# A change to a kernel

A Trainium2 kernel in raw Bass. Each change is traced through the code before it is run; then its result is given, and at the end why.

## The inputs

From the reference program:

~~~python
kernel_name = 'mk_hybrid_d1_jaxref_r8_a42d21'
~~~

The reference program's inputs, by name, type and shape:

~~~text
L0_attn_a_u: float32 [16, 256, 128]
L0_attn_a_W_in: float32 [548, 128]
L0_attn_a_conv_w: float32 [288, 1, 4]
L0_attn_a_conv_b: float32 [288]
L0_attn_a_dt_bias: float32 [4]
L0_attn_a_A_log: float32 [4]
L0_attn_a_D: float32 [4]
L0_attn_a_norm_w: float32 [256]
L0_attn_a_W_out: float32 [128, 256]
L0_attn_b_Win: float32 [512, 128]
L0_attn_b_A_log: float32 [256, 16]
L0_attn_b_WB: float32 [16, 128]
L0_attn_b_WC: float32 [16, 128]
L0_attn_b_Wdt: float32 [256, 128]
L0_attn_b_bdt: float32 [256]
L0_attn_b_dt_bias: float32 [256]
L0_attn_b_gamma: float32 [256]
L0_attn_b_beta: float32 [256]
L0_attn_b_Wout: float32 [128, 256]
L0_ffn_wqkv: float32 [2, 128, 1536]
L0_ffn_q_scale: float32 [2, 64]
L0_ffn_k_scale: float32 [2, 64]
L0_ffn_wo: float32 [2, 512, 128]
L0_ffn_ln_g: float32 [2, 128]
L0_ffn_ln_b: float32 [2, 128]
L0_ffn_w1: float32 [2, 128, 682]
L0_ffn_b1: float32 [2, 682]
L0_ffn_w2: float32 [2, 341, 128]
L0_ffn_b2: float32 [2, 128]
~~~

## The kernel

This version passes the check below. Parts that the changes do not touch are left out, as marked.

~~~python
import numpy as np
import concourse.bass as bass
from concourse import mybir
from contextlib import ExitStack
D, SEQ, BATCH = 128, 256, 16
NT = 2 * SEQ
PAIRS = BATCH // 2
NTOK = BATCH * SEQ
HEADS, DH, WINDOW, DEPTH = 8, 64, 64, 2
INNER = HEADS * DH
HID = 341
HID_TILES = [(0, 128), (128, 128), (256, HID - 256)]
DI = 256
NS = 16
SSD_HEADS = 4
CONV = 4
MASKED = -1e30
QK_SCALE = 8.0
SS_SCALE = 2.0 ** 32
SS_FLOOR = 2.0 ** -63
LN_UNSCALE = 16 * float(np.log(2.0))
NORM_CLIP = 1e12
EPS = 1e-5
def layout(sizes):
    at, out = 0, {}
    for name, n in sizes:
        out[name] = (at, n)
        at += n
    return out, at
FIRST, N_FIRST = layout([
# ... lines 31 to 33 left out
LAYER = [("wqkv", 3 * INNER), ("wo", 4 * 128), ("w1", 2 * HID), ("w2", 3 * 128),
         ("b1", 6), ("b2", 1), ("lg", 1), ("lb", 1), ("qks", 4 * DH)]
REST, N_REST = layout(
# ... lines 37 to 40 left out
BF, N_BF = layout([("ident16", 128), ("band", 384), ("causal", 384), ("sel", 32 * 128)])
def program(nc, x_in, first_in, rest_in, bf_in, out):
    f32, bf16 = mybir.dt.float32, mybir.dt.bfloat16
    ACT, ALU, AX = mybir.ActivationFunctionType, mybir.AluOpType, mybir.AxisListType
    ctx = ExitStack()
    with ctx:
        def sb(name, shape, dt=f32):
            return ctx.enter_context(nc.sbuf_tensor(name, shape, dt))
        def sem(name):
            return ctx.enter_context(nc.semaphore(name))
        X = sb("X", [128, NTOK])
# ... lines 52 to 54 left out
        def F(name, a=0, b=None, p=128):
            at, n = FIRST[name]
            return first[0:p, at + a:at + (n if b is None else b)]
        def W(name, a=0, b=None, p0=0, p=128):
            at, n = REST[name]
            return rest[p0:p, at + a:at + (n if b is None else b)]
        def T16(name, a=0, b=None, p=128):
            at, n = BF[name]
            return tabs16[0:p, at + a:at + (n if b is None else b)]
        ARENA = 24832
        arena = sb("arena", [128, ARENA])
        used = {}
        def shared(phase, shape):
            at = used.get(phase, 0)
            n = int(np.prod(shape[1:]))
            used[phase] = at + n
            assert used[phase] <= ARENA
            a = arena[0:shape[0], at:at + n]
            if len(shape) == 3:
                a = a.rearrange("p (a b) -> p a b", a=shape[1])
            if len(shape) == 4:
                a = a.rearrange("p (a b c) -> p a b c", a=shape[1], b=shape[2])
            return a
        psum = ctx.enter_context(nc.psum_tensor("psum", [128, 8, 512], f32))
        bank = [psum[:, k, :] for k in range(8)]
        STAT = bank[7]
        XC = sb("XC", [128, NT])
        CEN = sb("CEN", [128, NT])
        LSQ = sb("LSQ", [128, NT])
        LLOG = sb("LLOG", [128, NT])
        LRS = sb("LRS", [128, NT])
        ln_in = sem("ln_in")
        ln_mean = sem("ln_mean")
        ln_cen = sem("ln_cen")
# ... lines 89 to 92 left out
        ln_out = sem("ln_out")
        def ln_pe(pe, n, src):
            pe.wait_ge(ln_in, n + 1)
            nc.tensor.matmul(STAT, F("mean128"), src, start=True, stop=True).then_inc(ln_mean, 1)
            pe.wait_ge(ln_sq, n + 1)
            nc.tensor.matmul(STAT, F("mean128"), LSQ[:, :], start=True, stop=True).then_inc(ln_var, 1)
        def ln_act(act, n):
            act.wait_ge(ln_cen, n + 1)
            nc.scalar.activation(LSQ[:, :], CEN[:, :], ACT.Square).then_inc(ln_sq, 1)
            act.wait_ge(ln_var, n + 1)
            nc.scalar.activation(LLOG[:, :], STAT, ACT.Ln, bias=eps_col[:, :]).then_inc(ln_log, 1)
            act.wait_ge(ln_log, n + 1)
            nc.scalar.activation(LRS[:, :], LLOG[:, :], ACT.Exp, scale=-0.5).then_inc(ln_rs, 1)
        def ln_dve(dve, n, src, dst):
            dve.wait_ge(ln_mean, n + 1)
            nc.vector.tensor_tensor(CEN[:, :], src, STAT, ALU.subtract).then_inc(ln_cen, 1)
            dve.wait_ge(ln_rs, n + 1)
            dve.wait_ge(ln_cen, n + 1)
            nc.vector.tensor_tensor(dst, pair(CEN), pair(LRS), ALU.mult).then_inc(ln_out, 1)
        def pair(t):
            return t[:, :].rearrange("p (b t) -> p b t", b=2)
        eps_col = sb("eps_col", [128, 1])
# ... lines 115 to 132 left out
        XN = sb("XN", [128, 2, SEQ + CONV - 1])
        ZS = shared("ssd", [128, 2, NT])
        XA = shared("ssd", [128, 2, NT])
        BA = shared("ssd", [NS, NT])
        CA = shared("ssd", [NS, NT])
        sp = sb("sp", [128, 10, 16])
        adt = sb("adt", [128, 16])
        AM = sb("AM", [128, 2, 3, 128])
        LM = shared("ssd", [128, 2, 384])
        MM = shared("ssd", [128, 2, 384])
        XT = shared("ssd", [128, 4, DI])
        Y = shared("ssd", [128, 2, NT])
        YS = shared("ssd", [128, 2, NT])
# ... lines 146 to 169 left out
        SLOTS = DEPTH * PAIRS
        R = shared("layers", [128, 2, NT])
        QKT = [shared("layers", [128, 8, NT]) for _ in range(2)]
        VT = [shared("layers", [128, 4, INNER]) for _ in range(2)]
        OT = [shared("layers", [128, 4, NT]) for _ in range(2)]
        HA = sb("HA", [128, NT])
        HF = sb("HF", [128, NT])
        HN = sb("HN", [128, NT])
        SQ = shared("layers", [128, 2, INNER])
        CQ = shared("layers", [128, 2, INNER])
        SQN = shared("layers", [128, 2, INNER])
        QK = shared("layers", [128, 2, 2 * INNER])
        SS = sb("SS", [128, 2, 16])
        SL = sb("SL", [128, 2, 16])
        SR = sb("SR", [128, 2, 16])
        SC = sb("SC", [128, 2, 16])
        NB = sb("NB", [128, 2, 2])
        LS = sb("LS", [128, 2, 2])
        RC = sb("RC", [128, 2, 2])
        P = sb("P", [128, 2, 384])
        PT = shared("layers", [128, 2, 384])
        GE = shared("layers", [128, 3, NT])
        S_BANK, P_BANK, O_BANK, D_BANK = (0, 1), (2, 3), 4, (5, 6)
# ... lines 193 to 210 left out
        f_r2 = sem("f_r2")
# ... lines 212 to 225 left out
        f_qkt = sem("f_qkt")
        class Norm:
            def __init__(self, tag):
                (self.ready, self.mean, self.cen, self.sq, self.var, self.log, self.rs, self.out) = (
                    sem(f"{tag}_{x}") for x in ("ready", "mean", "cen", "sq", "var", "log", "rs", "out"))
        inner, outer = Norm("fi"), Norm("fo")
        used["mamba"] = used["ssd"]
        XI = shared("mamba", [128, 2, NT])
        SPB = shared("mamba", [128, 4, 2, NT])
        U = shared("mamba", [128, 2, NT])
        LD = shared("mamba", [128, 2, NT])
        BR = shared("mamba", [32, 2, NT])
        BS = sb("BS", [96, NT], bf16)
        RG = shared("mamba", [128, 2, NT])
        AB = shared("mamba", [128, 2, NT])
        WU = SPB[:, 0, :, :]
        VB = SPB[:, 1, :, :]
        HS = SPB[:, 2, :, :]
        PC = SPB[:, 3, :, :]
# ... lines 245 to 275 left out
        LN_A, LN_M = 0, PAIRS
        class Slot:
            def __init__(self, eng, ph, i, j):
                self.eng, self.ph, self.i, self.j = eng, ph, i, j
                self.stream, self.layer = j % 2, j % 4 // 2
            def wait(self, semaphore, per, n, slot=0):
                const = per * (SLOTS * self.ph + self.j + slot) + n
                if isinstance(self.i, int):
                    if 4 * per * self.i + const > 0:
                        self.eng.wait_ge(semaphore, 4 * per * self.i + const)
                else:
                    assert const > 0
                    self.eng.wait_ge(semaphore, self.i * (4 * per) + const)
            def pair(self, slot):
                m = self.j + slot
                return self.i * 2 + (2 * (m // 4) + m % 2)
            def wait_pair(self, semaphore, slot):
                m = self.j + slot
                const = PAIRS * self.ph + 2 * (m // 4) + m % 2 + 1
                self.eng.wait_ge(semaphore, self.i * 2 + const)
            def turns(self):
                return self.j % 4 in (3, 0)
        def passes(eng, ph, slot):
            slot(Slot(eng, ph, 0, -1), attention=False, post=False, pre=True)
            slot(Slot(eng, ph, 0, 0), attention=True, post=False, pre=True)
            with eng.Fori(0, SLOTS // 4 - 1) as i:
                for j in range(1, 5):
                    slot(Slot(eng, ph, i, j), attention=True, post=True, pre=True)
            for j in range(1, 4):
                slot(Slot(eng, ph, SLOTS // 4 - 1, j), attention=True, post=True, pre=j < 3)
            slot(Slot(eng, ph, SLOTS // 4, 0), attention=False, post=True, pre=False)
        @block.sync
        def _(sp_):
            sp_.dma_start(first[:, :], first_in).then_inc(in_first, 16)
            sp_.dma_start(X[:, :], x_in).then_inc(in_x, 16)
            sp_.dma_start(tabs16[:, :], bf_in).then_inc(in_first, 16)
            sp_.dma_start(rest[:, :], rest_in).then_inc(in_rest, 16)
            with sp_.Fori(0, PAIRS) as i:
                sp_.wait_ge(f_x, i + (PAIRS + 1))
                sp_.dma_start(out[:, bass.ds(i * NT, NT)], X[:, bass.ds(i * NT, NT)]).then_inc(out_done, 16)
            sp_.wait_ge(out_done, 16 * PAIRS)
# ... lines 317 to 343 left out
            def layers_pool(ph):
                passes(pool, ph, pool_slot)
# ... lines 346 to 358 left out
        def _(pe):
# ... lines 360 to 391 left out
                def segsum(q):
                    seg = bank[q % 2]
                    pe.wait_ge(a_am, i * 8 + (q + 1))
                    if q >= 2:
                        pe.wait_ge(a_lm, i * 8 + (q - 1))
                    mm(seg[:, 0:384], T16("ident16"), T16("causal"), start=True, stop=False)
                    mm(seg[:, 0:128], AM[:, q % 2, 0, :], F("le"), start=False, stop=False)
                    mm(seg[:, 128:256], AM[:, q % 2, 0, :], F("ones"), start=False, stop=False)
                    mm(seg[:, 128:256], AM[:, q % 2, 2, :], F("le"), start=False, stop=False)
                    mm(seg[:, 256:384], AM[:, q % 2, 1, :], F("le"), start=False, stop=True).then_inc(a_seg, 1)
                def head_out(q):
                    b, h = divmod(q, SSD_HEADS)
                    pe.wait_ge(a_mm, i * 8 + (q + 1))
                    y = bank[2 + h // 2][64 * (h % 2):64 * (h % 2) + 64, :]
                    xh = XT[:, :, DH * h:DH * h + DH]
                    mm(y[:, SEQ * b:SEQ * b + SEQ], xh[:, 2 * b, :], MM[:, q % 2, 0:256], start=True, stop=False)
                    mm(y[:, SEQ * b + 128:SEQ * b + SEQ], xh[:, 2 * b + 1, :], MM[:, q % 2, 256:384],
                       start=False, stop=True).then_inc(a_y, 1)
# ... lines 410 to 438 left out
            def scores(k, u):
                h, b = u % HEADS, u // HEADS
                k.wait(f_exp, 16, u - 1)
                k.wait(f_qkt, 4, 2 * b + 2)
                s, rows = bank[S_BANK[u % 2]], slice(64 * (h % 2), 64 * (h % 2) + 64)
                q, key = QKT[k.stream][rows, h // 2, :], QKT[k.stream][rows, 4 + h // 2, :]
                mm(s[:, 0:384], T16("ident16"), T16("band"), start=True, stop=False)
                mm(s[:, 0:192], q[:, SEQ * b + 128:SEQ * b + 256], key[:, SEQ * b + 64:SEQ * b + 256],
                   start=False, stop=False)
                mm(s[:, 256:384], q[:, SEQ * b:SEQ * b + 128], key[:, SEQ * b:SEQ * b + 128],
                   start=False, stop=True).then_inc(f_sim, 1)
            def flip(k, u):
                k.wait(f_p, 16, u + 1)
                k.wait(f_ptd if u % 2 else f_pta, 8, u // 2)
                for c in range(3):
                    last = nc.tensor.transpose(bank[P_BANK[u % 2]][:, 128 * c:128 * c + 128],
                                               P[:, u % 2, 128 * c:128 * c + 128], F("ident"))
                last.then_inc(f_ptp, 1)
            def weigh(k, u):
                h, b = u % HEADS, u // HEADS
                k.wait(f_ptd if u % 2 else f_pta, 8, u // 2 + 1)
                if u % 2 == 0:
                    k.wait(f_oe, 8, u // 2)
                if h == 0:
                    k.wait(f_v, 4, 2 * b + 2)
                o = bank[O_BANK][64 * (h % 2):64 * (h % 2) + 64, :]
                value = VT[k.stream][:, :, DH * h:DH * h + DH]
                mm(o[:, 128:256], value[:, 2 * b + 1, :], PT[:, u % 2, 128:256], start=True, stop=False)
                mm(o[:, 128:256], value[:, 2 * b, :], PT[:, u % 2, 0:128], start=False, stop=True)
                mm(o[:, 0:128], value[:, 2 * b, :], PT[:, u % 2, 256:384], start=True, stop=True).then_inc(f_pv, 1)
            def out_projection(k):
                l = (k.j - 1) % 4 // 2
                k.wait(f_oe, 8, 8, slot=-1)
                for j in range(4):
                    last = mm(STAT, W(f"wo{l}", 128 * j, 128 * j + 128), OT[(k.j - 1) % 2][:, j, :],
                              start=j == 0, stop=j == 3)
                last.then_inc(f_at, 1)
            def inner_mean(k):
                k.wait(inner.ready, 1, 1, slot=-1)
                mm(STAT, F("mean128"), HF[:, :], start=True, stop=True).then_inc(inner.mean, 1)
            def inner_var(k):
                k.wait(inner.sq, 1, 1, slot=-1)
                mm(STAT, F("mean128"), LSQ[:, :], start=True, stop=True).then_inc(inner.var, 1)
            GATE_BANK = (D_BANK[0], D_BANK[1], 7)
            def gate_half(k):
                l = (k.j - 1) % 4 // 2
                k.wait(inner.out, 1, 1, slot=-1)
                for m, (at, size) in enumerate(HID_TILES):
                    mm(bank[GATE_BANK[m]][0:size, :], W(f"w1{l}", HID + at, HID + at + size), HN[:, :],
                       start=True, stop=True).then_inc(f_g, 1)
            def other_half(k):
                l = (k.j - 1) % 4 // 2
                for m, (at, size) in enumerate(HID_TILES):
                    k.wait(f_ge, 3, m + 1, slot=-1)
                    mm(bank[GATE_BANK[m]][0:size, :], W(f"w1{l}", at, at + size), HN[:, :],
                       start=True, stop=True).then_inc(f_a, 1)
            def down_projection(k, m):
                l = (k.j - 1) % 4 // 2
                size = HID_TILES[m][1]
                k.wait(f_ga, 3, m + 1, slot=-1)
                last = mm(bank[D_BANK[0]], W(f"w2{l}", 128 * m, 128 * m + 128, p=size), GE[0:size, m, :],
                          start=m == 0, stop=m == 2)
                if m == 2:
                    last.then_inc(f_ff, 1)
            def outer_mean(k):
                k.wait_pair(outer.ready, 1)
                k.wait(f_r2, 1, 1, slot=-1)
                mm(bank[D_BANK[0]], F("mean128"), XC[:, :], start=True, stop=True).then_inc(outer.mean, 1)
            def outer_var(k):
                k.wait_pair(outer.sq, 1)
                mm(bank[D_BANK[0]], F("mean128"), LSQ[:, :], start=True, stop=True).then_inc(outer.var, 1)
            def project(k, tt):
                l = (k.j + 1) % 4 // 2
                if tt == 0:
                    k.wait(f_h, 1, 1, slot=1)
                elif tt == 1:
                    k.wait(f_prod, 4, 1, slot=1)
                else:
                    k.wait(f_qkt, 4, tt - 1, slot=1)
                x = HA[:, 128 * tt:128 * tt + 128]
                for part in range(2):
                    last = mm(bank[D_BANK[part]], x, W(f"wqkv{l}", INNER * part, INNER * part + INNER), start=True, stop=True)
                last.then_inc(f_pj, 1)
                k.wait(f_v, 4, tt, slot=1)
                mm(STAT, x, W(f"wqkv{l}", 2 * INNER, 3 * INNER), start=True, stop=True).then_inc(f_vp, 1)
            def to_features(k, tt):
                k.wait(f_qk, 4, tt + 1, slot=1)
                if tt < 3:
                    k.wait(f_prod, 4, tt + 2, slot=1)
                else:
                    k.wait(f_qkt, 4, 3, slot=1)
                for c in range(8):
                    last = nc.tensor.transpose(bank[D_BANK[c // 4]][:, 128 * (c % 4):128 * (c % 4) + 128],
                                               QK[:, tt % 2, 128 * c:128 * c + 128], F("ident"))
                last.then_inc(f_xp, 1)
            def pe_dense(k, h, post, pre):
                if post:
                    {0: lambda: out_projection(k), 2: lambda: inner_mean(k), 4: lambda: inner_var(k),
                     6: lambda: gate_half(k), 8: lambda: other_half(k), 10: lambda: down_projection(k, 0),
                     11: lambda: down_projection(k, 1), 12: lambda: down_projection(k, 2)}.get(h, lambda: None)()
                if pre and k.turns():
                    {14: lambda: outer_mean(k), 16: lambda: outer_var(k)}.get(h, lambda: None)()
                if pre:
                    {18: lambda: project(k, 0), 20: lambda: project(k, 1), 23: lambda: to_features(k, 0),
                     24: lambda: project(k, 2), 26: lambda: to_features(k, 1), 27: lambda: project(k, 3),
                     29: lambda: to_features(k, 2), 31: lambda: to_features(k, 3)}.get(h, lambda: None)()
            def pe_slot(k, attention, post, pre):
                if attention:
                    scores(k, 0)
                for u in range(16):
                    if attention and u < 15:
                        scores(k, u + 1)
                    pe_dense(k, 2 * u, post, pre)
                    if attention:
                        flip(k, u)
                    pe_dense(k, 2 * u + 1, post, pre)
                    if attention and u >= 1:
                        weigh(k, u - 1)
                if attention:
                    weigh(k, 15)
            def layers_pe(ph):
                passes(pe, ph, pe_slot)
            layers_pe(0)
            with pe.Fori(0, PAIRS) as i:
                ln_pe(pe, i + LN_M, XC[:, :])
                pe.wait_ge(ln_out, i + (LN_M + 1))
                for k in range(2):
                    mm(bank[k][:, :], W("b_wdt", 128 * k, 128 * k + 128), HN[:, :], start=True, stop=True).then_inc(m_pr, 1)
                for k in range(4):
                    mm(bank[2 + k][:, :], W("b_win", 128 * k, 128 * k + 128), HN[:, :], start=True, stop=True).then_inc(m_pr, 1)
                mm(bank[6][0:32, :], W("b_wbc"), HN[:, :], start=True, stop=True).then_inc(m_pr, 1)
                pe.wait_ge(m_bs, i * 3 + 3)
                pe.wait_ge(m_bd, i * 2 + 2)
                pe.wait_ge(m_ev, i * 4 + 4)
                pe.wait_ge(m_u, i + 1)
                def spread(s):
                    if s >= 3:
                        pe.wait_ge(m_pc, i * 32 + (2 * s - 4))
                    mm(spread_bank[s % 3][0][:, :], T16("sel", 128 * s, 128 * s + 128, p=96), BS[:, :], start=True, stop=True)
                    mm(spread_bank[s % 3][1][:, :], T16("sel", 128 * (NS + s), 128 * (NS + s) + 128, p=96), BS[:, :],
                       start=True, stop=True).then_inc(m_bc, 1)
# ... lines 580 to 601 left out
        def _(act):
            A = nc.scalar.activation
            EXP_LN = "natural_log_exp_and_others"
# ... lines 605 to 608 left out
            with act.Fori(0, PAIRS) as i:
# ... lines 610 to 627 left out
                for q in range(8):
                    act.wait_ge(a_seg, i * 8 + (q + 1))
                    if q >= 2:
                        act.wait_ge(a_mm, i * 8 + (q - 1))
                    A(LM[:, q % 2, :], bank[q % 2][:, 0:384], ACT.Exp).then_inc(a_lm, 1)
                for k in range(2):
                    act.wait_ge(a_yg, i * 2 + (k + 1))
                    A(YS[:, k, :], Y[:, k, :], ACT.Square).then_inc(a_ysq, 1)
                act.wait_ge(a_ms, i + 1)
                A(LLOG[:, :], STAT, ACT.Ln, bias=eps_col[:, :]).then_inc(a_log, 1)
                act.wait_ge(a_log, i + 1)
                A(LRS[:, :], LLOG[:, :], ACT.Exp, scale=-0.5).then_inc(a_rs, 1)
            act.wait_ge(pre_b, 1)
            def exponentials(k, u):
                k.wait(f_nb, 16, u + 1)
                k.wait(f_ptp, 16, u - 1)
                s = bank[S_BANK[u % 2]]
                A(P[:, u % 2, 64:256], s[:, 0:192], ACT.Exp, bias=NB[:, u % 2, 0:1], accum_out=LS[:, u % 2, 0:1])
                A(P[:, u % 2, 256:384], s[:, 256:384], ACT.Exp, bias=NB[:, u % 2, 1:2],
                  accum_out=LS[:, u % 2, 1:2]).then_inc(f_exp, 1)
            def flipped_act(k, u):
                k.wait(f_ptp, 16, u + 1)
                k.wait(f_pv, 16, u - 1)
                A(PT[:, 0, :], bank[P_BANK[0]][:, 0:384], ACT.Copy).then_inc(f_pta, 1)
            def output(k, n):
                b, j = divmod(n, 4)
                k.wait(f_pv, 16, 2 * n + 2)
                A(OT[k.stream][:, j, SEQ * b:SEQ * b + SEQ], bank[O_BANK][:, 0:256], ACT.Copy).then_inc(f_oe, 1)
            def square_centred(k, norm, wait):
                wait(norm.cen)
                A(LSQ[:, :], CEN[:, :], ACT.Square).then_inc(norm.sq, 1)
            def inverse_root(k, norm, wait, src):
                wait(norm.var)
                A(LLOG[:, :], src, ACT.Ln, bias=eps_col[:, :]).then_inc(norm.log, 1)
                wait(norm.log)
                A(LRS[:, :], LLOG[:, :], ACT.Exp, scale=-0.5).then_inc(norm.rs, 1)
            def gelus(k):
                l = (k.j - 1) % 4 // 2
                for m, (at, size) in enumerate(HID_TILES):
                    k.wait(f_g, 3, m + 1, slot=-1)
                    A(GE[0:size, m, :], bank[(D_BANK[0], D_BANK[1], 7)[m]][0:size, :], ACT.Gelu,
                      bias=b1f[0:size, l, 3 + m:4 + m]).then_inc(f_ge, 1)
                nc.scalar.preload_act_table_set(EXP_LN)
            def squares(k, tt):
                k.wait(f_pj, 4, tt + 1, slot=1)
                k.wait(f_ss, 4, tt, slot=1)
                A(SQ[:, :, :], qk_bank, ACT.Square).then_inc(f_sq, 1)
            def values(k, tt):
                k.wait(f_vp, 4, tt + 1, slot=1)
                A(VT[(k.j + 1) % 2][:, tt, :], STAT, ACT.Copy).then_inc(f_v, 1)
            def norms(k, tt):
                k.wait(f_ss, 4, tt + 1, slot=1)
                A(SL[:, tt % 2, :], SS[:, tt % 2, :], ACT.Ln, bias=floor_col[:, :], scale=SS_SCALE).then_inc(f_sl, 1)
                k.wait(f_sl, 4, tt + 1, slot=1)
                A(SR[:, tt % 2, :], SL[:, tt % 2, :], ACT.Exp, bias=unscale_col[:, :], scale=-0.5).then_inc(f_sr, 1)
            def features(k, tt):
                k.wait(f_xp, 4, tt + 1, slot=1)
                A(QKT[(k.j + 1) % 2][:, :, 128 * tt:128 * tt + 128], qk_bank.rearrange("p a (c t) -> p (a c) t", t=128),
                  ACT.Copy).then_inc(f_qkt, 1)
            def act_dense(k, h, post, pre):
                if post:
                    inner_at = lambda s: k.wait(s, 1, 1, slot=-1)
                    {3: lambda: square_centred(k, inner, inner_at), 5: lambda: inverse_root(k, inner, inner_at, STAT),
                     7: lambda: gelus(k)}.get(h, lambda: None)()
                if pre and k.turns():
                    outer_at = lambda s: k.wait_pair(s, 1)
                    {15: lambda: square_centred(k, outer, outer_at),
                     17: lambda: inverse_root(k, outer, outer_at, bank[D_BANK[0]])}.get(h, lambda: None)()
                if pre:
                    {19: lambda: (squares(k, 0), values(k, 0)), 20: lambda: norms(k, 0),
                     21: lambda: (squares(k, 1), values(k, 1)), 22: lambda: norms(k, 1), 24: lambda: features(k, 0),
                     25: lambda: (squares(k, 2), values(k, 2)), 26: lambda: norms(k, 2), 27: lambda: features(k, 1),
                     28: lambda: (squares(k, 3), values(k, 3)), 29: lambda: norms(k, 3), 30: lambda: features(k, 2),
                     31: lambda: features(k, 3)}.get(h, lambda: None)()
            def act_slot(k, attention, post, pre):
                if attention:
                    exponentials(k, 0)
                for u in range(16):
                    if attention and u < 15:
                        exponentials(k, u + 1)
                    act_dense(k, 2 * u, post, pre)
                    if attention and u % 2 == 0:
                        flipped_act(k, u)
                        if u >= 2:
                            output(k, u // 2 - 1)
                    act_dense(k, 2 * u + 1, post, pre)
                if attention:
                    output(k, 7)
            def layers_act(ph):
                nc.scalar.preload_act_table_set(EXP_LN)
                passes(act, ph, act_slot)
            layers_act(0)
            with act.Fori(0, PAIRS) as i:
                nc.scalar.preload_act_table_set(EXP_LN)
                ln_act(act, i + LN_M)
                for k in range(2):
                    act.wait_ge(m_pr, i * 7 + (k + 1))
                    A(SPB[:, 0, k, :], bank[k][:, :], ACT.Abs, bias=dt_bias_b[:, k:k + 1]).then_inc(m_a1, 1)
                act.wait_ge(m_a1, i * 2 + 2)
                A(SPB[:, 1, :, :], SPB[:, 0, :, :], ACT.Exp, scale=-1.0).then_inc(m_a2, 1)
                act.wait_ge(m_d, i * 8 + 1)
                A(SPB[:, 3, :, :], SPB[:, 2, :, :], ACT.Ln).then_inc(m_a3, 1)
                for k in range(2):
                    act.wait_ge(m_pr, i * 7 + (k + 3))
# ... lines 732 to 738 left out
                act.wait_ge(m_d, i * 8 + 8)
                A(LD[:, :, :], SPB[:, 3, :, :], ACT.Ln).then_inc(m_ld, 1)
                for k in range(2):
                    act.wait_ge(m_pr, i * 7 + (k + 5))
# ... lines 743 to 764 left out
        def _(dve):
            v = nc.vector
            TT, TS, STT = v.tensor_tensor, v.tensor_scalar, v.scalar_tensor_tensor
# ... lines 768 to 852 left out
            TS(sg_bias[:, :], W("b_alog"), -1.0, float(np.log(2.0)), ALU.mult, ALU.add)
            TS(th_bias[:, :], W("b_alog"), -0.5, float(0.5 * np.log(2.0)), ALU.mult, ALU.add).then_inc(pre_b, 1)
            dve.wait_ge(pre_b, 1)
            dve.wait_ge(a_x, PAIRS)
            def shifted(src, dst, done):
                v.tensor_copy(dst[0:64, :], src[0:64, :])
                v.tensor_copy(dst[64:128, :].rearrange("p (b t) -> p b t", b=2)[:, :, 1:],
                              src[64:128, :].rearrange("p (b t) -> p b t", b=2)[:, :, 0:SEQ - 1]).then_inc(done, 1)
            def maxima(k, u):
                k.wait(f_sim, 16, u + 1)
                k.wait(f_exp, 16, u - 1)
                v.reduce_max(NB[:, u % 2, :], bank[S_BANK[u % 2]][:, 0:384].rearrange("p (k s) -> p k s", k=2), AX.X,
                             negate=True).then_inc(f_nb, 1)
            def probabilities(k, u):
                k.wait(f_exp, 16, u + 1)
                v.reciprocal(RC[:, u % 2, :], LS[:, u % 2, :]).then_inc(f_rc, 1)
                k.wait(f_rc, 16, u + 1)
                TS(P[:, u % 2, 64:256], P[:, u % 2, 64:256], RC[:, u % 2, 0:1], None, ALU.mult)
                TS(P[:, u % 2, 256:384], P[:, u % 2, 256:384], RC[:, u % 2, 1:2], None, ALU.mult).then_inc(f_p, 1)
            def flipped_dve(k, u):
                k.wait(f_ptp, 16, u + 1)
                k.wait(f_pv, 16, u - 1)
                v.tensor_copy(PT[:, 1, :], bank[P_BANK[1]][:, 0:384]).then_inc(f_ptd, 1)
            def after_attention(k):
                s = (k.j - 1) % 2
                k.wait(f_at, 1, 1, slot=-1)
                TT(R[:, s, :], R[:, s, :], STAT, ALU.add).then_inc(f_r1, 1)
                k.wait(f_r1, 1, 1, slot=-1)
                shifted(R[:, s, :], HF, inner.ready)
            def centre(src, mean, norm, wait):
                wait(norm.mean)
                TT(CEN[:, :], src, mean, ALU.subtract).then_inc(norm.cen, 1)
            def normalise(dst, norm, wait):
                wait(norm.rs)
                wait(norm.cen)
                TT(dst, CEN[:, :], LRS[:, :], ALU.mult).then_inc(norm.out, 1)
            def gated(k):
                l = (k.j - 1) % 4 // 2
                for m, (at, size) in enumerate(HID_TILES):
                    k.wait(f_a, 3, m + 1, slot=-1)
                    STT(GE[0:size, m, :], bank[(D_BANK[0], D_BANK[1], 7)[m]][0:size, :], b1f[0:size, l, m:m + 1],
                        GE[0:size, m, :], ALU.add, ALU.mult).then_inc(f_ga, 1)
            def after_feed_forward(k, pre):
                s, l = (k.j - 1) % 2, (k.j - 1) % 4 // 2
                k.wait(f_ff, 1, 1, slot=-1)
                STT(R[:, s, :], bank[D_BANK[0]], W(f"b2{l}"), R[:, s, :], ALU.add, ALU.add).then_inc(f_r2, 1)
                k.wait(f_r2, 1, 1, slot=-1)
                if l == DEPTH - 1:
                    xs = X[:, bass.ds(k.pair(-1) * NT, NT)]
                    TT(xs, xs, R[:, s, :], ALU.add).then_inc(f_x, 1)
                elif pre:
                    shifted(R[:, s, :], HA, f_h)
            def next_pair(k, post):
                v.tensor_copy(XC[:, :], X[:, bass.ds(k.pair(1) * NT, NT)]).then_inc(outer.ready, 1)
            def begin_pair(k, post):
                s = (k.j + 1) % 2
                if post:
                    k.wait_pair(f_x, -1)
                normalise(R[:, s, :], outer, lambda x: k.wait_pair(x, 1))
                k.wait_pair(outer.out, 1)
                shifted(R[:, s, :], HA, f_h)
            def products(k, tt):
                l = (k.j + 1) % 4 // 2
                k.wait(f_sq, 4, tt + 1, slot=1)
                k.wait(f_rope, 4, tt, slot=1)
                x = qk_bank.rearrange("p a (h r d) -> p a h r d", h=HEADS, r=2)
                cos = tab[:, l, tt % 2, 0:2, :].unsqueeze(2).to_broadcast([128, 2, HEADS, DH])
                TT(CQ[:, :, :].rearrange("p a (h d) -> p a h d", h=HEADS), qk_bank.rearrange("p a (h d) -> p a h d", h=HEADS),
                   cos, ALU.mult)
                y = SQN[:, :, :].rearrange("p a (h r d) -> p a h r d", h=HEADS, r=2)
                for r in range(2):
                    sin = tab[:, l, tt % 2, 2:4, 32 * r:32 * r + 32].unsqueeze(2).to_broadcast([128, 2, HEADS, 32])
                    last = TT(y[:, :, :, r, :], x[:, :, :, 1 - r, :], sin, ALU.mult)
                last.then_inc(f_prod, 1)
            def sums(k, tt):
                k.wait(f_sq, 4, tt + 1, slot=1)
                v.reduce_sum(SS[:, tt % 2, :], SQ[:, :, :].rearrange("p a (h d) -> p (a h) d", d=DH), AX.X).then_inc(f_ss, 1)
            def clipped(k, tt):
                k.wait(f_sr, 4, tt + 1, slot=1)
                k.wait(f_qk, 4, tt - 1, slot=1)
                TS(SC[:, tt % 2, :], SR[:, tt % 2, :], NORM_CLIP, None, ALU.min).then_inc(f_sc, 1)
            def dve_dense(k, h, post, pre):
                if post:
                    inner_at = lambda s: k.wait(s, 1, 1, slot=-1)
                    {1: lambda: after_attention(k), 3: lambda: centre(HF[:, :], STAT, inner, inner_at),
                     5: lambda: normalise(HN[:, :], inner, inner_at), 9: lambda: gated(k),
                     13: lambda: after_feed_forward(k, pre)}.get(h, lambda: None)()
                if pre and k.turns():
                    outer_at = lambda s: k.wait_pair(s, 1)
                    {12: lambda: next_pair(k, post), 15: lambda: centre(XC[:, :], bank[D_BANK[0]], outer, outer_at),
                     17: lambda: begin_pair(k, post)}.get(h, lambda: None)()
                if pre:
                    {19: lambda: (sums(k, 0), products(k, 0)), 20: lambda: clipped(k, 0),
                     21: lambda: (sums(k, 1), products(k, 1)), 22: lambda: clipped(k, 1),
                     25: lambda: (sums(k, 2), products(k, 2)), 26: lambda: clipped(k, 2),
                     28: lambda: (sums(k, 3), products(k, 3)), 29: lambda: clipped(k, 3)}.get(h, lambda: None)()
            def dve_slot(k, attention, post, pre):
                if attention:
                    maxima(k, 0)
                    probabilities(k, 0)
                for u in range(16):
                    if attention and u < 15:
                        maxima(k, u + 1)
                    dve_dense(k, 2 * u, post, pre)
                    if attention and u < 15:
                        probabilities(k, u + 1)
                    dve_dense(k, 2 * u + 1, post, pre)
                    if attention and u % 2:
                        flipped_dve(k, u)
            def layers_dve(ph):
                passes(dve, ph, dve_slot)
            layers_dve(0)
            dve.wait_ge(f_x, PAIRS)
            with dve.Fori(0, PAIRS) as i:
                xs = X[:, bass.ds(i * NT, NT)]
                v.tensor_copy(XC[:, :], xs).then_inc(ln_in, 1)
                dve.wait_ge(ln_in, i + (LN_M + 1))
                ln_dve(dve, i + LN_M, XC[:, :], pair(HN))
# ... lines 971 to 1000 left out
                def times_b(k):
                    if k % 2 == 0:
                        dve.wait_ge(m_bc, i * 16 + (k // 2 + 1))
                    dve.wait_ge(m_wu, i * 32 + (k + 1))
                    if k >= 2:
                        dve.wait_ge(m_hs, i * 64 + (2 * k - 2))
                    TT(VB[:, k % 2, :], WU[:, k % 2, :], spread_bank[k // 2 % 3][0][:, :], ALU.mult).then_inc(m_vb, 1)
                def states(k):
                    dve.wait_ge(m_vb, i * 32 + (k + 1))
                    dve.wait_ge(m_ab, i * 32 + (k + 1))
                    if k >= 2:
                        dve.wait_ge(m_pc, i * 32 + (k - 1))
                    for b in range(2):
                        cols = slice(SEQ * b, SEQ * b + SEQ)
                        v.tensor_tensor_scan(HS[:, k % 2, cols], AB[:, k % 2, cols], VB[:, k % 2, cols], 0.0,
                                             ALU.mult, ALU.add).then_inc(m_hs, 1)
                def times_c(k):
                    dve.wait_ge(m_hs, i * 64 + (2 * k + 2))
                    if k >= 2:
                        dve.wait_ge(m_acc, i * 32 + (k - 1))
                    TT(PC[:, k % 2, :], HS[:, k % 2, :], spread_bank[k // 2 % 3][1][:, :], ALU.mult).then_inc(m_pc, 1)
# ... lines 1022 to 1058 left out
    scale = base[None, :] ** ((t.astype(np.float64) - SEQ // 2) / (WINDOW // 2))[:, None]
    cos, sin = np.cos(freqs), np.sin(freqs)
    def halves(a, sign):
        return np.concatenate([sign * a, a], 1)
# ... lines 1063 to 1081 left out
def pack(sizes, total, parts, dtype):
    out = np.zeros((128, total), dtype)
    for name, (at, n) in sizes.items():
        a = parts[name]
        out[:a.shape[0], at:at + n] = a
    return out
def kernel(**inputs):
# ... lines 1089 to 1094 left out
    A = {k[10:]: a for k, a in g.items() if k.startswith("L0_attn_a_")}
    B = {k[10:]: a for k, a in g.items() if k.startswith("L0_attn_b_")}
    L = {k[7:]: a for k, a in g.items() if k.startswith("L0_ffn_")}
    def cols(a, n):
        return a.reshape(n, 128, -1).transpose(1, 0, 2).reshape(128, -1)
    f.update({
        "a_win": A["W_in"].T, "a_convw": np.tile(A["conv_w"][:, 0, :].T.reshape(1, -1), (128, 1)),
        "a_convb": cols(A["conv_b"][:256, None], 2), "a_convb_bc": A["conv_b"][256:].reshape(2, NS).T,
        "a_dtb": np.tile(A["dt_bias"][None, :], (128, 4)), "a_alog": np.tile(A["A_log"][None, :], (128, 4)),
        "a_d": cols(np.repeat(A["D"], DH)[:, None], 2), "a_normw": cols(A["norm_w"][:, None], 2),
        "a_wout": cols(A["W_out"].T, 2)})
    for l in range(DEPTH):
# ... lines 1107 to 1111 left out
        r.update({
# ... lines 1113 to 1115 left out
            f"qks{l}": np.tile(np.concatenate([qs, ks, np.roll(qs, DH // 2), np.roll(ks, DH // 2)])[None, :], (128, 1))})
# ... lines 1117 to 1123 left out
    args = [nc.dram_tensor(f"in_{k}", a.shape, mybir.dt.from_np(a.dtype), kind="ExternalInput").ap()
            for k, a in arrays.items()]
    out = nc.dram_tensor("out", (D, NTOK), mybir.dt.float32, kind="ExternalOutput").ap()
# ... lines 1127 to 1130 left out
~~~

## The check

Each version is built for the chip and then run in the instruction-level simulator with its race detector on. The run must end, and the outputs must be finite and agree with the reference within bounds. A version can fail by a data race, a semaphore race, a deadlock, NaN or inf, wrong values, a read of memory that it has not written, or a refusal by the build. The simulator fills memory that was never written with NaN and refuses most reads of bytes that still belong to an earlier tile.

## Change 1, to the kernel above

~~~diff
--- before.py
+++ after.py
@@ -81,8 +81,9 @@
         XC = sb("XC", [128, NT])
         CEN = sb("CEN", [128, NT])
         LSQ = sb("LSQ", [128, NT])
-        LLOG = sb("LLOG", [128, NT])
-        LRS = sb("LRS", [128, NT])
+        LLOG = LRS = LSQ
+        CEN2 = sb("CEN2", [128, NT])
+        LSQ2 = sb("LSQ2", [128, NT])
         ln_in = sem("ln_in")
         ln_mean = sem("ln_mean")
         ln_cen = sem("ln_cen")
@@ -480,9 +481,12 @@
                 k.wait(inner.sq, 1, 1, slot=-1)
                 mm(STAT, F("mean128"), LSQ[:, :], start=True, stop=True).then_inc(inner.var, 1)
             GATE_BANK = (D_BANK[0], D_BANK[1], 7)
-            def gate_half(k):
+            def gate_half(k, pre):
                 l = (k.j - 1) % 4 // 2
                 k.wait(inner.out, 1, 1, slot=-1)
+                k.wait(f_qkt, 4, 4)
+                if pre and k.turns():
+                    k.wait_pair(outer.log, 1)
                 for m, (at, size) in enumerate(HID_TILES):
                     mm(bank[GATE_BANK[m]][0:size, :], W(f"w1{l}", HID + at, HID + at + size), HN[:, :],
                        start=True, stop=True).then_inc(f_g, 1)
@@ -502,11 +506,11 @@
                     last.then_inc(f_ff, 1)
             def outer_mean(k):
                 k.wait_pair(outer.ready, 1)
-                k.wait(f_r2, 1, 1, slot=-1)
+                k.wait(f_qkt, 4, 4)
                 mm(bank[D_BANK[0]], F("mean128"), XC[:, :], start=True, stop=True).then_inc(outer.mean, 1)
             def outer_var(k):
                 k.wait_pair(outer.sq, 1)
-                mm(bank[D_BANK[0]], F("mean128"), LSQ[:, :], start=True, stop=True).then_inc(outer.var, 1)
+                mm(bank[D_BANK[0]], F("mean128"), LSQ2[:, :], start=True, stop=True).then_inc(outer.var, 1)
             def project(k, tt):
                 l = (k.j + 1) % 4 // 2
                 if tt == 0:
@@ -532,22 +536,33 @@
                                                QK[:, tt % 2, 128 * c:128 * c + 128], F("ident"))
                 last.then_inc(f_xp, 1)
             def pe_dense(k, h, post, pre):
-                if post:
-                    {0: lambda: out_projection(k), 2: lambda: inner_mean(k), 4: lambda: inner_var(k),
-                     6: lambda: gate_half(k), 8: lambda: other_half(k), 10: lambda: down_projection(k, 0),
-                     11: lambda: down_projection(k, 1), 12: lambda: down_projection(k, 2)}.get(h, lambda: None)()
-                if pre and k.turns():
-                    {14: lambda: outer_mean(k), 16: lambda: outer_var(k)}.get(h, lambda: None)()
-                if pre:
-                    {18: lambda: project(k, 0), 20: lambda: project(k, 1), 23: lambda: to_features(k, 0),
-                     24: lambda: project(k, 2), 26: lambda: to_features(k, 1), 27: lambda: project(k, 3),
-                     29: lambda: to_features(k, 2), 31: lambda: to_features(k, 3)}.get(h, lambda: None)()
+                if h == 0 and post:
+                    out_projection(k)
+                elif h == 1 and pre and k.turns():
+                    outer_mean(k)
+                elif h == 3 and post:
+                    inner_mean(k)
+                elif h == 5 and pre and k.turns():
+                    outer_var(k)
+                elif h == 6 and post:
+                    inner_var(k)
+                elif h == 9 and post:
+                    gate_half(k, pre)
+                elif h == 12 and post:
+                    other_half(k)
+                elif h in (14, 15, 16) and post:
+                    down_projection(k, h - 14)
+                elif h in (19, 21, 25, 28) and pre:
+                    project(k, (19, 21, 25, 28).index(h))
+                elif h in (23, 26, 30, 31) and pre:
+                    to_features(k, (23, 26, 30, 31).index(h))
             def pe_slot(k, attention, post, pre):
                 if attention:
                     scores(k, 0)
+                    scores(k, 1)
                 for u in range(16):
-                    if attention and u < 15:
-                        scores(k, u + 1)
+                    if attention and u < 14:
+                        scores(k, u + 2)
                     pe_dense(k, 2 * u, post, pre)
                     if attention:
                         flip(k, u)
@@ -653,14 +668,14 @@
                 b, j = divmod(n, 4)
                 k.wait(f_pv, 16, 2 * n + 2)
                 A(OT[k.stream][:, j, SEQ * b:SEQ * b + SEQ], bank[O_BANK][:, 0:256], ACT.Copy).then_inc(f_oe, 1)
-            def square_centred(k, norm, wait):
+            def square_centred(norm, wait, centred, square):
                 wait(norm.cen)
-                A(LSQ[:, :], CEN[:, :], ACT.Square).then_inc(norm.sq, 1)
-            def inverse_root(k, norm, wait, src):
+                A(square, centred, ACT.Square).then_inc(norm.sq, 1)
+            def inverse_root(norm, wait, variance, root):
                 wait(norm.var)
-                A(LLOG[:, :], src, ACT.Ln, bias=eps_col[:, :]).then_inc(norm.log, 1)
+                A(root, variance, ACT.Ln, bias=eps_col[:, :]).then_inc(norm.log, 1)
                 wait(norm.log)
-                A(LRS[:, :], LLOG[:, :], ACT.Exp, scale=-0.5).then_inc(norm.rs, 1)
+                A(root, root, ACT.Exp, scale=-0.5).then_inc(norm.rs, 1)
             def gelus(k):
                 l = (k.j - 1) % 4 // 2
                 for m, (at, size) in enumerate(HID_TILES):
@@ -685,31 +700,40 @@
                 A(QKT[(k.j + 1) % 2][:, :, 128 * tt:128 * tt + 128], qk_bank.rearrange("p a (c t) -> p (a c) t", t=128),
                   ACT.Copy).then_inc(f_qkt, 1)
             def act_dense(k, h, post, pre):
-                if post:
-                    inner_at = lambda s: k.wait(s, 1, 1, slot=-1)
-                    {3: lambda: square_centred(k, inner, inner_at), 5: lambda: inverse_root(k, inner, inner_at, STAT),
-                     7: lambda: gelus(k)}.get(h, lambda: None)()
-                if pre and k.turns():
-                    outer_at = lambda s: k.wait_pair(s, 1)
-                    {15: lambda: square_centred(k, outer, outer_at),
-                     17: lambda: inverse_root(k, outer, outer_at, bank[D_BANK[0]])}.get(h, lambda: None)()
-                if pre:
-                    {19: lambda: (squares(k, 0), values(k, 0)), 20: lambda: norms(k, 0),
-                     21: lambda: (squares(k, 1), values(k, 1)), 22: lambda: norms(k, 1), 24: lambda: features(k, 0),
-                     25: lambda: (squares(k, 2), values(k, 2)), 26: lambda: norms(k, 2), 27: lambda: features(k, 1),
-                     28: lambda: (squares(k, 3), values(k, 3)), 29: lambda: norms(k, 3), 30: lambda: features(k, 2),
-                     31: lambda: features(k, 3)}.get(h, lambda: None)()
+                def inner_at(semaphore):
+                    k.wait(semaphore, 1, 1, slot=-1)
+                def outer_at(semaphore):
+                    k.wait_pair(semaphore, 1)
+                if h == 3 and pre and k.turns():
+                    square_centred(outer, outer_at, CEN2[:, :], LSQ2[:, :])
+                elif h == 5 and post:
+                    square_centred(inner, inner_at, CEN[:, :], LSQ[:, :])
+                elif h == 7 and post:
+                    inverse_root(inner, inner_at, STAT, LSQ[:, :])
+                elif h == 10 and post:
+                    gelus(k)
+                if h == 6 and pre and k.turns():
+                    inverse_root(outer, outer_at, bank[D_BANK[0]], LSQ2[:, :])
+                if h in (20, 22, 26, 29) and pre:
+                    squares(k, (20, 22, 26, 29).index(h))
+                    values(k, (20, 22, 26, 29).index(h))
+                if h in (21, 23, 27, 30) and pre:
+                    norms(k, (21, 23, 27, 30).index(h))
+                if h in (24, 27, 31) and pre:
+                    features(k, (24, 27, 31).index(h))
+                if h == 31 and pre:
+                    features(k, 3)
             def act_slot(k, attention, post, pre):
                 if attention:
                     exponentials(k, 0)
                 for u in range(16):
                     if attention and u < 15:
                         exponentials(k, u + 1)
+                    if attention and u % 2 and u >= 3:
+                        output(k, (u - 3) // 2)
                     act_dense(k, 2 * u, post, pre)
                     if attention and u % 2 == 0:
                         flipped_act(k, u)
-                        if u >= 2:
-                            output(k, u // 2 - 1)
                     act_dense(k, 2 * u + 1, post, pre)
                 if attention:
                     output(k, 7)
@@ -879,13 +903,13 @@
                 TT(R[:, s, :], R[:, s, :], STAT, ALU.add).then_inc(f_r1, 1)
                 k.wait(f_r1, 1, 1, slot=-1)
                 shifted(R[:, s, :], HF, inner.ready)
-            def centre(src, mean, norm, wait):
+            def centre(norm, wait, src, mean, dst):
                 wait(norm.mean)
-                TT(CEN[:, :], src, mean, ALU.subtract).then_inc(norm.cen, 1)
-            def normalise(dst, norm, wait):
+                TT(dst, src, mean, ALU.subtract).then_inc(norm.cen, 1)
+            def normalise(norm, wait, centred, root, dst):
                 wait(norm.rs)
                 wait(norm.cen)
-                TT(dst, CEN[:, :], LRS[:, :], ALU.mult).then_inc(norm.out, 1)
+                TT(dst, centred, root, ALU.mult).then_inc(norm.out, 1)
             def gated(k):
                 l = (k.j - 1) % 4 // 2
                 for m, (at, size) in enumerate(HID_TILES):
@@ -902,13 +926,13 @@
                     TT(xs, xs, R[:, s, :], ALU.add).then_inc(f_x, 1)
                 elif pre:
                     shifted(R[:, s, :], HA, f_h)
-            def next_pair(k, post):
+            def next_pair(k):
                 v.tensor_copy(XC[:, :], X[:, bass.ds(k.pair(1) * NT, NT)]).then_inc(outer.ready, 1)
             def begin_pair(k, post):
                 s = (k.j + 1) % 2
                 if post:
                     k.wait_pair(f_x, -1)
-                normalise(R[:, s, :], outer, lambda x: k.wait_pair(x, 1))
+                normalise(outer, lambda x: k.wait_pair(x, 1), CEN2[:, :], LSQ2[:, :], R[:, s, :])
                 k.wait_pair(outer.out, 1)
                 shifted(R[:, s, :], HA, f_h)
             def products(k, tt):
@@ -932,27 +956,39 @@
                 k.wait(f_qk, 4, tt - 1, slot=1)
                 TS(SC[:, tt % 2, :], SR[:, tt % 2, :], NORM_CLIP, None, ALU.min).then_inc(f_sc, 1)
             def dve_dense(k, h, post, pre):
-                if post:
-                    inner_at = lambda s: k.wait(s, 1, 1, slot=-1)
-                    {1: lambda: after_attention(k), 3: lambda: centre(HF[:, :], STAT, inner, inner_at),
-                     5: lambda: normalise(HN[:, :], inner, inner_at), 9: lambda: gated(k),
-                     13: lambda: after_feed_forward(k, pre)}.get(h, lambda: None)()
-                if pre and k.turns():
-                    outer_at = lambda s: k.wait_pair(s, 1)
-                    {12: lambda: next_pair(k, post), 15: lambda: centre(XC[:, :], bank[D_BANK[0]], outer, outer_at),
-                     17: lambda: begin_pair(k, post)}.get(h, lambda: None)()
-                if pre:
-                    {19: lambda: (sums(k, 0), products(k, 0)), 20: lambda: clipped(k, 0),
-                     21: lambda: (sums(k, 1), products(k, 1)), 22: lambda: clipped(k, 1),
-                     25: lambda: (sums(k, 2), products(k, 2)), 26: lambda: clipped(k, 2),
-                     28: lambda: (sums(k, 3), products(k, 3)), 29: lambda: clipped(k, 3)}.get(h, lambda: None)()
+                def inner_at(semaphore):
+                    k.wait(semaphore, 1, 1, slot=-1)
+                def outer_at(semaphore):
+                    k.wait_pair(semaphore, 1)
+                if h == 0 and pre and k.turns():
+                    next_pair(k)
+                elif h == 1 and post:
+                    after_attention(k)
+                elif h == 4 and post:
+                    centre(inner, inner_at, HF[:, :], STAT, CEN[:, :])
+                elif h == 8 and post:
+                    normalise(inner, inner_at, CEN[:, :], LSQ[:, :], HN[:, :])
+                elif h == 13 and post:
+                    gated(k)
+                elif h == 17 and post:
+                    after_feed_forward(k, pre)
+                if h == 2 and pre and k.turns():
+                    centre(outer, outer_at, XC[:, :], bank[D_BANK[0]], CEN2[:, :])
+                if h == 18 and pre and k.turns():
+                    begin_pair(k, post)
+                if h in (20, 22, 26, 29) and pre:
+                    sums(k, (20, 22, 26, 29).index(h))
+                    products(k, (20, 22, 26, 29).index(h))
+                if h in (21, 23, 27, 30) and pre:
+                    clipped(k, (21, 23, 27, 30).index(h))
             def dve_slot(k, attention, post, pre):
                 if attention:
                     maxima(k, 0)
+                    maxima(k, 1)
                     probabilities(k, 0)
                 for u in range(16):
-                    if attention and u < 15:
-                        maxima(k, u + 1)
+                    if attention and u < 14:
+                        maxima(k, u + 2)
                     dve_dense(k, 2 * u, post, pre)
                     if attention and u < 15:
                         probabilities(k, u + 1)
~~~

### Trace

1. The hunks, in order.
 - Buffers: `LLOG = LRS = LSQ`, plus new `CEN2` and `LSQ2`, each [128, 512] fp32. Two tensors go and two come, so SBUF size is unchanged.
 - `gate_half(k, pre)` gains `k.wait(f_qkt, 4, 4)` and a conditional wait on `outer.log`.
 - `outer_mean` swaps its `f_r2` wait for `k.wait(f_qkt, 4, 4)`. `outer_var` reads `LSQ2`.
 - `pe_dense` gets new step numbers. `pe_slot` runs `scores` two units ahead.
 - `square_centred` and `inverse_root` take buffers as arguments, and Ln and Exp work in place.
 - `act_dense` gets new steps, and `output` moves to odd `u`.
 - `centre`, `normalise` and `next_pair` are re-signed, with `CEN2`/`LSQ2` for the outer norm.
 - `dve_dense` gets new steps, and `maxima` runs two ahead.

2. Does the alias break `ln_act`? Square writes LSQ and PE reads it; Ln overwrites it after `act.wait_ge(ln_var, n + 1)`, which that matmul increments; Exp waits on `ln_log`. The product on VectorE waits on `ln_rs`. The next Square waits on `ln_cen`, incremented by a VectorE subtract queued behind the product, and the Trainium skill gives VectorE a strict FIFO queue. The SSD reader of `LRS` after `a_rs` is left out, so nothing is claimed about it. For the printed lines the alias holds.

3. Does the inner/outer split hold? In a turning slot ACT runs outer Square (h 3), inner Square (5), outer root (6), inner root (7). The outer chain touches only `CEN2`/`LSQ2`, the inner only `CEN`/`LSQ`. `normalise` waits on `rs` and `cen` of its own norm. Each buffer is written before its first read: `CEN2` by `centre` at h 2, `LSQ2` by Square behind `outer.cen`. Closed by those waits.

4. Do the scores overrun a bank? `scores(k, u + 2)` reuses the bank of `u`, and its `k.wait(f_exp, 16, u - 1)` evaluates to a count of u+1 within the slot, so `exponentials(u)` has finished. First trip: `scores(2)` needs one exp. Middle: `scores(9)` needs eight. Last: `scores(15)` at u=13 needs fourteen. `maxima(u)` is ordered before `exponentials(u)` by `f_nb`. NB reuse at `maxima(u + 2)` waits for the same exp. No overlap.

5. Does the earlier issue make a cycle in attention? PE at trip u needs exp(u), which ACT issues at trip u-1; ACT's exp(u+1) at trip u needs flip(u-1) from PE trip u-1 and `maxima(u+1)` from DVE trip u-1. Every edge goes back a trip or to an earlier point of the same trip. `output(0)`, now at u=3, needs weigh(1) from PE trip 2, and weigh(2) at PE trip 3 needs `f_oe` 1. Last: `output(6)` at u=15 needs weigh(13) from trip 14; `output(7)` follows the loop. Acyclic.

6. Is bank 5 shared safely by outer norm and gate? `outer_mean` writes it at h 1. Its `f_qkt` wait is 4j+4 in static slots: j=-1 gives 0, which `if ... > 0` skips; j=0 gives 4, the four features produced in slot -1. So the last transposes have been copied out. `gate_half` overwrites bank 5 only after `outer.log`, raised by the Ln that reads the variance; `centre` read the mean earlier in that chain. The removed `f_r2` wait protected the down projection's result, which now comes later in the slot; the previous slot's result was consumed before `f_h` let `project` start. This ordering closes.

7. Do the dense steps h 19 to 31 still meet? `project(2)` at 25 needs `f_qkt` 1, from `features(0)` at ACT 24, after transposes at PE 23. Those need `products(1)` at DVE 22. `project(3)` at 28 needs `features(1)` at 27. `to_features(2)` at 30 needs `products(3)` at 29. The part of `pool_slot` that produces `f_qk` and `f_rope` is left out. No printed edge points forward.

8. Now the new unconditional wait in `gate_half`: can `k.wait(f_qkt, 4, 4)` always be met? Count the supply. `features` is the printed increment of `f_qkt`, four times per slot with `pre` true. SLOTS = DEPTH * PAIRS = 2 * 8 = 16. In `passes`: j=-1 prepares slot 0 and j=0 prepares slot 1; the loop has three trips of four slots, preparing 2 to 13; the tail with i=3 has pre true for j=1 and 2, preparing 14 and 15. That is 16 slots and 64 increments in this phase. Before the mamba phase only `layers_act(0)` calls it, so no second phase adds more by then.

9. Demand, first trip: `gate_half` first runs at i=0, j=1, waiting for 4*1+4 = 8; slots 0 and 1 have given 8. Middle: i=1, j=2 waits 16+8+4 = 28, and slots 0 to 6 have given 28. Tail: i=3, j=3 waits 48+12+4 = 64, exactly the total.

10. Demand, last: `slot(Slot(eng, ph, SLOTS // 4, 0), attention=False, post=True, pre=False)`. Here i=4, j=0. `pe_slot` still calls `pe_dense(k, 9, True, False)`, and `elif h == 9 and post: gate_half(k, pre)` is taken. In `Slot.wait`, const = 4 * (16*0 + 0 + 0) + 4 = 4, and the integer branch waits for 4*4*4 + 4 = 68. This would be the features of slot 16, which does not exist in this phase.

11. Could another increment supply four more? The existing users count four per slot: `scores` waits 4j+2b+2, `project` waits `tt - 1` of the next slot. An extra source in left-out lines of this phase would let those waits pass early, so 64 is consistent with the printed counts. The guard `if pre and k.turns()` covers only the `outer.log` wait, not this one. `outer_mean` runs only with `pre` true, so its copy never reaches 68 in this phase.

12. Consequence: PE stops in the last slot before the gate matmuls. `f_g` stays short, ACT stops in `gelus`, DVE stops in `gated` on `f_a`, and the last `f_x` never comes. `dve.wait_ge(f_x, PAIRS)` and the later mamba phase never begin.

13. Weighing. The aliases, bank 5 sharing and look-ahead close on printed waits. The count of 68 against a supply of 64 is certain on every schedule. The forecast is a hang on TensorE in the final layer slot, with the other engines waiting behind it.

Verdict before the run: it deadlocks (chance of passing: 3 in 100).

### Result

The version deadlocked.

~~~text
DeadlockException: Deadlock detected!
simulate(): machine quiescent with 49 timeline(s) still parked — deadlock:
  core 0 I-12582: parked on SemWait { wait: SyncWait { sync_type: semaphore, id: 154, ant_name: Some("f_a"), wait_mode: sem_ge_imm, wait_value: Some(46), wait_reg: None }, receive_overhead_ns: 7 }
  core 0 I-15235: parked on SemWait { wait: SyncWait { sync_type: semaphore, id: 158, ant_name: Some("f_x"), wait_mode: sem_ge_reg, wait_value: None, wait_reg: Some("SP_tmp_61") }, receive_overhead_ns: 0 }
  core 0 I-369: parked on SemWait { wait: SyncWait { sync_type: semaphore, id: 200, ant_name: Some("m_rg"), wait_mode: sem_ge_reg, wait_value: None, wait_reg: Some("Pool_tmp_365") }, receive_overhead_ns: 8 }
  core 0 I-3806: parked on SemWait { wait: SyncWait { sync_type: semaphore, id: 172, ant_name: Some("f_qkt"), wait_mode: sem_ge_imm, wait_value: Some(68), wait_reg: None }, receive_overhead_ns: 29 }
[cut]
~~~

## Trying a fix

Step 10 found it: the parked `f_qkt` wait of 68 is `k.wait(f_qkt, 4, 4)` in the final `gate_half`, against 64 increments; `f_a` 46 follows from it. A repair must skip the wait there, yet keep it at the tail's `j=3`, also without `pre`. The message is cut.

~~~diff
--- before.py
+++ after.py
@@ -485,5 +485,6 @@
                 l = (k.j - 1) % 4 // 2
                 k.wait(inner.out, 1, 1, slot=-1)
-                k.wait(f_qkt, 4, 4)
+                if k.j > 0:
+                    k.wait(f_qkt, 4, 4)
                 if pre and k.turns():
                     k.wait_pair(outer.log, 1)
~~~

`gate_half` runs with `j` 1 to 4, plus the final slot's `j=0`, the only call now skipped. There the scores of slot 15 have already made TensorE wait for 64, so its banks are free. The tail's `j=3` keeps its own wait for 64. The risk left is the later mamba phase, reached for the first time with `LLOG = LRS = LSQ`; its printed waits order those uses, but some lines are left out. Chance of passing: 88 in 100.

The patched version passed the check.

The pass confirms the cure and that the mamba phase runs with the aliases; the patched version was not run on a chip. Of the change, only the added wait in the closing slot is given up. "the only call now skipped" is wrong: the call still runs, and only its wait is skipped. "must" is too strong for the tail's `j=3`: `inner.out` already follows the last `features(k, 3)`, run in the slot before; dropping that wait was not run. "so its banks are free" needs more than the wait for 64, which shows only that the last transposes have been copied out. That the gate and down projections of the tail's `j=3` have been read as well follows from `inner.out`, whose ScalarE and VectorE steps are queued behind those reads.

## Why change 1 failed

The rule is arithmetic from the code: a wait above the supply that can land before it is never met. The Trainium skill's page on debugging hangs lists unsatisfiable semaphore waits as a cause, so a chip would hang too (not run).

Before the change `gate_half` waited on `inner.out` alone. That sufficed: ScalarE's strict FIFO queue puts the previous slot's `features` ahead of the inner Square, on which `inner.out` rests.

The trace in hindsight. The forecast was right. Step 10 decided it, set against the supply in step 8; both recount correctly for this phase, as do the counts in step 9. The message confirms step 12 for TensorE on `f_qkt` and, through the `f_a` wait, VectorE in `gated`; the ACT wait in `gelus` is not in the printed part of the message. Step 11's doubt about an unseen source of `f_qkt` is settled: the count never reached the closing slot's target. Steps 2 and 7 left open the SSD reader of `LRS` and part of `pool_slot`; the patched version keeps the aliases and the dense step numbers and passes in the simulator.

To carry over. When a wait with a per-slot target is added to a helper that also runs in a pipeline's closing slot, compute the target there and compare it with the number of increments that can land before it, since the producer may be switched off by a different flag (`pre`) from the one that calls the helper (`post`).
